# A change to a kernel

A Trainium2 kernel in raw Bass. Each change is traced through the code before it is run; then its result is given, and at the end why.

## The inputs

The reference program's inputs, by name, type and shape:

~~~text
x: float32 [4, 512, 128]
cond_1024: float32 [4, 128]
ctx_1024: float32 [4, 77, 128]
mask_BxS2_bf1: bool [4, 77]
mask_SxS_bk0: bool [512, 512]
L0_xcond_adaLN_W: float32 [128, 1152]
L0_xcond_adaLN_b: float32 [1152]
L0_xcond_norm1_w: float32 [128]
L0_xcond_qkv_W: float32 [128, 384]
L0_xcond_attn_out_W: float32 [128, 128]
L0_xcond_normc_w: float32 [128]
L0_xcond_cq_W: float32 [128, 128]
L0_xcond_ck_W: float32 [128, 128]
L0_xcond_cv_W: float32 [128, 128]
L0_xcond_co_W: float32 [128, 128]
L0_xcond_norm2_w: float32 [128]
L0_xcond_mlp_W1: float32 [128, 512]
L0_xcond_mlp_b1: float32 [512]
L0_xcond_mlp_W2: float32 [512, 128]
L0_xcond_mlp_b2: float32 [128]
L1_xcond_w_ada: float32 [128, 1152]
L1_xcond_b_ada: float32 [1152]
L1_xcond_w_qkv: float32 [128, 384]
L1_xcond_b_qkv: float32 [384]
L1_xcond_w_so: float32 [128, 128]
L1_xcond_b_so: float32 [128]
L1_xcond_w_q: float32 [128, 128]
L1_xcond_b_q: float32 [128]
L1_xcond_w_kv: float32 [128, 256]
L1_xcond_b_kv: float32 [256]
L1_xcond_w_co: float32 [128, 128]
L1_xcond_b_co: float32 [128]
L1_xcond_w_m1: float32 [128, 1024]
L1_xcond_b_m1: float32 [1024]
L1_xcond_w_m2: float32 [512, 128]
L1_xcond_b_m2: float32 [128]
L2_xcond_Wq: float32 [128, 128]
L2_xcond_bq: float32 [128]
L2_xcond_Wkv: float32 [128, 256]
L2_xcond_bkv: float32 [256]
L2_xcond_Wp: float32 [128, 128]
L2_xcond_bp: float32 [128]
L2_xcond_Wss_q: float32 [128, 256]
L2_xcond_bss_q: float32 [256]
L2_xcond_Wss_kv: float32 [128, 256]
L2_xcond_bss_kv: float32 [256]
L3_xcond_ada_w: float32 [128, 768]
L3_xcond_ada_b: float32 [768]
L3_xcond_qkv_w: float32 [128, 384]
L3_xcond_qkv_b: float32 [384]
L3_xcond_self_o_w: float32 [128, 128]
L3_xcond_self_o_b: float32 [128]
L3_xcond_norm2_g: float32 [128]
L3_xcond_norm2_b: float32 [128]
L3_xcond_q_w: float32 [128, 128]
L3_xcond_q_b: float32 [128]
L3_xcond_kv_w: float32 [128, 256]
L3_xcond_kv_b: float32 [256]
L3_xcond_cross_o_w: float32 [128, 128]
L3_xcond_cross_o_b: float32 [128]
L3_xcond_mlp_w1: float32 [128, 512]
L3_xcond_mlp_b1: float32 [512]
L3_xcond_mlp_w2: float32 [512, 128]
L3_xcond_mlp_b2: float32 [128]
~~~

## The kernel

This version passes the check below. Parts that the changes do not touch are left out, as marked.

~~~python
import numpy as np
import concourse.bass as bass
from concourse import mybir
from contextlib import ExitStack
f32, bf16, u8 = mybir.dt.float32, mybir.dt.bfloat16, mybir.dt.uint8
ALU, ACT, AX = mybir.AluOpType, mybir.ActivationFunctionType, mybir.AxisListType
B, L, C, H, D, LC = 4, 512, 128, 16, 8, 77
PT = 128
NT = L // PT
G = 4
ITEMS = B * (H // G)
COMBOS = 6
E2 = 2
ROWS8 = 8
HALF64 = D * ROWS8
# ... lines 16 to 44 left out
    at, n = {}, 0
    for name, k in table:
        at[name] = n
# ... lines 48 to 53 left out
PHASES = [
    dict(ln=0, proj=("L0_xcond_qkv_W", None), kv=True, att=0, rope=True),
    dict(ln=1, post=("L0_xcond_attn_out_W", None, 0), proj=("L0_xcond_cq_W", None), att=1),
    dict(ln=2, post=("L0_xcond_co_W", None, 1),
         mlp=("L0_xcond_mlp_W1", "L0_xcond_mlp_b1", "L0_xcond_mlp_W2", "L0_xcond_mlp_b2", 2, False)),
    dict(ln=3, proj=("L1_xcond_w_qkv", "L1_xcond_b_qkv"), kv=True, att=2, roll=True),
    dict(ln=4, post=("L1_xcond_w_so", "L1_xcond_b_so", 3), proj=("L1_xcond_w_q", "L1_xcond_b_q"), att=3),
    dict(ln=5, post=("L1_xcond_w_co", "L1_xcond_b_co", 4),
         mlp=("L1_xcond_w_m1", "L1_xcond_b_m1", "L1_xcond_w_m2", "L1_xcond_b_m2", 5, True)),
    dict(ln=6, proj=("L2_xcond_Wq", "L2_xcond_bq"), att=4),
    dict(ln=7, post=("L2_xcond_Wp", "L2_xcond_bp", None), proj=("L3_xcond_qkv_w", "L3_xcond_qkv_b"), kv=True,
         att=5),
    dict(ln=8, post=("L3_xcond_self_o_w", "L3_xcond_self_o_b", 6), proj=("L3_xcond_q_w", "L3_xcond_q_b"),
         att=6),
# ... lines 68 to 72 left out
SELF, WINDOW, CROSS = "self", "window", "cross"
ATTS = [dict(kind=SELF, mask=True), dict(kind=CROSS, kc=0, mask=True), dict(kind=WINDOW),
        dict(kind=CROSS, kc=1, topk=True), dict(kind=CROSS, kc=2), dict(kind=SELF), dict(kind=CROSS, kc=3)]
CONTEXT = [("L0_xcond_ck_W", 0, "L0_xcond_cv_W", 0, None, None),
# ... lines 77 to 80 left out
N_ROWS = len(ROWS)
PARTS3 = 3
for a in ATTS:
    a["KT"] = NT if a["kind"] == SELF else 1
    a["KP"] = LC if a["kind"] == CROSS else PT
# ... lines 86 to 91 stand in the diff
M_SLOT = [n - (2 if full(n) else 3) for n in range(N)]
def att(n):
    return ATTS[n // ITEMS]
def sample(n):
    return n // G % B
# ... lines 97 to 102 left out
U0 = running(att(n)["KT"] for n in range(N))
def buffer_total(n, of):
    return sum(of(m) for m in range(n % NQ, n + 1, NQ))
LOADED = [buffer_total(n, lambda m: 16 if att(m)["kind"] == CROSS else 32) for n in range(N)]
MAX_ROWS = [buffer_total(n, lambda m: 64 if att(m)["KT"] > 1 else 0) for n in range(N)]
POST, LN, PROJ, MLP = {}, {}, {}, {}
Q_FIRST = -30
for k, after in enumerate(([1], [2, 3], [4], [5, 6], [7], [8], [9])):
# ... lines 111 to 128 left out
AT_VEC, AT_MOD0, AT_MASKS, AT_TURN_MASKS, AT_MOD, AT_SCALES, AT_BIAS, AT_MASK_ROWS = -29, -27, -20, -13, -11, -11, -3, -2
# ... lines 130 to 137 left out
MLP_NTH = {e: i for i, e in enumerate(in_order(MLP))}
SIDES = {(p, s, side): (PROJ[p, s] + side, side) for p, s in PROJ
         for side in range(2 if PHASES[p].get("kv") else 1)}
SIDE_NTH = {e: i for i, e in enumerate(in_order(SIDES))}
def at(table, q):
# ... lines 143 to 149 stand in the diff
        if 0 <= m < N and M_SLOT[m] == n:
            if full(m):
                out += [(m, 4 * r + 2 * half), (m, 4 * r + 2 * half + 1)]
            elif r % 2 == 0 and half == 0:
                out += [(m, r), (m, r + 1)]
    return out
def next_scores(n, r, half):
    if full(n):
        m, kt = (n, r + 1) if r < 3 else (n + 1, 0)
        return [(m, kt, half)] if m < N else []
    if not 0 <= n + 1 < N:
        return []
    if full(n + 1):
        return [(n + 1, 0, half)] if r == 3 else []
    return [(n + 1, 0, r // 2)] if r % 2 == 0 and half == 0 else []
def max_turn(n, r, half):
    if r == 0 and half == 1 and full(n + 1):
        return n + 1
    if r == 1 and half == 0 and 0 <= n + 2 < N and not full(n + 2):
        return n + 2
    return None
def since(eng, sem, count):
    if count > 0:
        eng.wait_ge(sem, count)
STEPS = [(AT_VEC, "cond"), (AT_MOD0, "scale0"), (AT_MOD0, "rot"), (AT_MASKS, "mask"), (AT_SCALES, "scales"),
         (AT_BIAS, "bias"), (CTN_AT - 3, "cstat"), (CTN_AT, "ctxn")]
# ... lines 176 to 179 left out
PROJ_OF = {PHASES[p]["att"]: p for p in range(len(PHASES)) if "att" in PHASES[p]}
def build(nc, x, ctx_in, mask_kv, mask_ss, ada, wts, vecs, bias_rows, rope, ident_in, select_in, fixed_in,
          minus_in, out):
    stack = ExitStack()
    with stack:
        def sb(name, shape, dt=f32):
            return stack.enter_context(nc.sbuf_tensor(name, shape, dt))
        def sem(name):
            return stack.enter_context(nc.semaphore(name))
        scr_shape = (B, E2, G, E2, D, ROWS8, L)
        q_scr = nc.dram_tensor("q_scr", scr_shape, bf16, kind="Internal").ap()
        k_scr = nc.dram_tensor("k_scr", scr_shape, bf16, kind="Internal").ap()
        kw_scr = nc.dram_tensor("kw_scr", scr_shape, bf16, kind="Internal").ap()
        c_scr = nc.dram_tensor("c_scr", (len(CONTEXT), E2, G, E2, D, ROWS8, B * LC), bf16, kind="Internal").ap()
# ... lines 194 to 200 left out
        SELECT = sb("SELECT", [PT, PARTS3 + N_ROWS])
        ROWSEL = sb("ROWSEL", [PT, N_ROWS], bf16)
        BIAS3 = sb("BIAS3", [PT, C], bf16)
        ONES = sb("ONES", [PT, PT])
        GCOL = sb("GCOL", [C, len(GATES), B])
        GATE = sb("GATE", [PT, len(GATES), B, C])
        SCSH = sb("SCSH", [C, 2, 11, B])
# ... lines 208 to 213 stand in the diff
        KS = sb("KS", [PT, NQ, E2, L], bf16)
        KC = sb("KC", [PT, 2, E2 * G, B * LC], bf16)
        P = sb("P", [PT, 2, G, L])
        UT = sb("UT", [PT, NT, L])
        V = sb("V", [PT, B, NT, H, D + 1])
        VC = sb("VC", [LC, len(CONTEXT), B, H, D + 1])
        OTS = sb("OTS", [PT, 2, L])
        ON = sb("ON", [PT, B, NT, C])
        SHARE = sb("SHARE", [PT, 6144], bf16)
        COS = SHARE[:, 0:1024].bitcast(f32)
# ... lines 224 to 236 stand in the diff
        JUNK = sb("JUNK", [PT, 2, L], bf16)
        MP = sb("MP", [PT, 4, NT, PT], bf16)
        MTS = sb("MTS", [PT, 4, L], bf16)
        MINUS = sb("MINUS", [PT, E2, PT], bf16)
        RC = sb("RC", [PT, 2, NT, G])
# ... lines 242 to 256 left out
        CXT, CZT, CREST = (UF[:, 2 * B * C + i * B * LC:2 * B * C + (i + 1) * B * LC] for i in range(3))
# ... lines 258 to 263 left out
        a_bank = [stack.enter_context(nc.psum_tensor(f"a_bank{i}", [PT, 512], f32)) for i in range(4)]
        d_bank = [stack.enter_context(nc.psum_tensor(f"d_bank{i}", [PT, 512], f32)) for i in range(3)]
        o_bank = stack.enter_context(nc.psum_tensor("o_bank", [PT, 512], f32))
        a_filled, a_drained, d_filled, d_drained = (
            sem(n) for n in ("a_filled", "a_drained", "d_filled", "d_drained"))
        A_OF, D_OF = {}, {}
        a_seen, d_seen = [0], [0]
        def a_new(what):
            A_OF[what] = len(A_OF)
            return A_OF[what]
# ... lines 274 to 276 left out
        def a_next(what):
            assert A_OF[what] == a_seen[0], (what, A_OF[what], a_seen[0])
            a_seen[0] += 1
            return A_OF[what]
        def d_next(what):
            assert D_OF[what] == d_seen[0], (what, D_OF[what], d_seen[0])
            d_seen[0] += 1
            return D_OF[what]
        ld_vec, ld_id, ld_ada0, ld_ada, ld_bias, ld_w0, ld_w1, ld_w2, ld_rope, ld_mask, ld_ctx, ld_minus = (
            sem(f"ld_{n}") for n in ("vec", "id", "ada0", "ada", "bias", "w0", "w1", "w2", "rope", "mask", "ctx",
# ... lines 287 to 293 stand in the diff
        ctx_k_dma = [sem(f"ctx_k_dma{l}") for l in range(len(CONTEXT))]
# ... lines 295 to 301 stand in the diff
        stats_ready, rstd_ready, ctx_rstd = sem("stats_ready"), sem("rstd_ready"), sem("ctx_rstd")
        xn_ready, q_roped, roped_part1, rest1, part2, part3 = (
            sem(n) for n in ("xn_ready", "q_roped", "roped_part1", "rest1", "part2", "part3"))
        mlp_added = [sem(f"mlp_added{s}") for s in range(B)]
        stored = sem("stored")
# ... lines 307 to 314 left out
        def channels(t):
            return t.rearrange("p g e d s t -> (p g e d) s t")
# ... lines 317 to 320 left out
        def _(pe):
            def key_of(n, h):
                e, pr = h % E2, h // E2
                rows = slice(e * HALF64, e * HALF64 + HALF64)
                it, u = sample(n), n % G
                if att(n)["kind"] == CROSS:
                    return KC[rows, att(n)["kc"] % 2, pr * G + u, it * LC:it * LC + LC]
                return KS[rows, n % NQ, pr, :]
            def query_of(n, h):
                e, pr = h % E2, h // E2
                return QS[e * HALF64:e * HALF64 + HALF64, n % NQ, pr, :]
            def m_scores(n, c):
                kind = att(n)["kind"]
                if c == 0:
                    pe.wait_ge(loaded[n % NQ], LOADED[n])
                    if kind == CROSS and n % ITEMS == 0:
                        pe.wait_ge(kc_loaded[att(n)["kc"]], 16)
                    if n == ITEMS:
                        pe.wait_ge(ld_minus, 16)
                i = d_new(("m", n, c))
                since(pe, d_drained, i - 2)
                o = d_bank[i % 3]
                if kind == SELF:
                    qt, h = divmod(c, G)
                    mm = pe.matmul(o[:, :], query_of(n, h)[:, qt * PT:qt * PT + PT], key_of(n, h),
                                   start=True, stop=True)
                elif kind == WINDOW:
                    for t in range(NT):
                        w = slice(t * PT, t * PT + PT)
                        mm = pe.matmul(o[:, w], query_of(n, c)[:, w], key_of(n, c)[:, w], start=True, stop=True)
                else:
                    for j in range(G):
                        qt, h = c // 2 * 2 + j // 2, j % 2 * 2 + c % 2
                        mm = pe.matmul(o[:, j * PT:j * PT + LC], query_of(n, h)[:, qt * PT:qt * PT + PT],
                                       key_of(n, h), start=True, stop=True)
                mm.then_inc(d_filled, 1)
            def turn_max(n):
                pe.wait_ge(max_split, n + 1)
                i = a_new(("max", n))
                since(pe, a_drained, i - 3)
                for qt in range(NT):
                    mm = pe.transpose(a_bank[i % 4][:, :].bitcast(bf16)[:, qt * PT:qt * PT + PT],
                                      MP[:, n % 4, qt, :], IDB[:, :])
                mm.then_inc(a_filled, 1)
            def t_scores(n, kt, pr):
                a = att(n)
# ... lines 367 to 372 stand in the diff
                        pe.wait_ge(a_drained, A_OF["max", n] + 1)
                    if topk:
                        pe.wait_ge(rest_marked, 4 * (n - TOPK0 + 1))
                i = a_new(("t", n, kt, 2 * pr))
                a_new(("t", n, kt, 2 * pr + 1))
                since(pe, a_drained, i - 2)
                for e in range(E2):
                    h = 2 * pr + e
                    o = a_bank[(i + e) % 4][0:KP, :]
                    if kind == WINDOW:
                        for t in range(NT):
                            w = slice(t * PT, t * PT + PT)
                            mm = pe.matmul(o[:, w], key_of(n, h)[:, w], query_of(n, h)[:, w],
                                           start=(t == 0), stop=False)
                    elif kind == CROSS:
                        mm = pe.matmul(o, key_of(n, h), query_of(n, h), start=True, stop=False)
                    else:
                        mm = pe.matmul(o, key_of(n, h)[:, kt * PT:kt * PT + PT], query_of(n, h), start=True,
# ... lines 391 to 396 stand in the diff
                        rows = slice(e * HALF64, e * HALF64 + HALF64)
                        mm = pe.matmul(o, MINUS[rows, pr, 0:KP], MTS[rows, n % 4, :], start=False, stop=not topk)
                        if not topk:
# ... lines 400 to 408 stand in the diff
                            mm = pe.matmul(o[:, qt * PT:qt * PT + PT], REST[:, n % 4, c, j, :], IDNEG[:, :],
                                           start=False, stop=(qt == NT - 1))
                        mm.then_inc(a_filled, 1)
            def value_of(n, h, t):
                it, head = sample(n), n % G * G + h
                if att(n)["kind"] == CROSS:
                    return VC[:, att(n)["kc"], it, head, :]
                return V[:, it, t, head, :]
            def pv(n, kt):
                a = att(n)
                KT, KP, kind = a["KT"], a["KP"], a["kind"]
                i = U0[n] + kt
                pe.wait_ge(a_drained, A_OF["t", n, kt, G - 1] + 1)
                if kt == 0:
                    since(pe, ot_copied, n)
                for t in range(NT if kind == WINDOW else 1):
                    w = slice(t * PT, t * PT + PT) if kind == WINDOW else slice(0, L)
                    for h in range(G):
                        mm = pe.matmul(o_bank[32 * h:32 * h + D + 1, w], value_of(n, h, t if kind == WINDOW else kt),
                                       P[0:KP, i % 2, h, w], start=(kt == 0), stop=(kt == KT - 1),
                                       tile_position=(0, 32 * h))
                mm.then_inc(pv_done, 1)
            def turn_out(n):
                pe.wait_ge(ot_copied, n + 1)
                i = d_new(("out", n))
                since(pe, d_drained, i - 2)
                for qt in range(NT):
                    mm = pe.transpose(d_bank[i % 3][:, qt * PT:qt * PT + PT], OTS[:, n % 2, qt * PT:qt * PT + PT],
                                      IDF[:, :])
                mm.then_inc(d_filled, 1)
            def slot(n, r, half):
                for m, c in chunks(n, r, half):
                    m_scores(m, c)
                for m, kt, pr in next_scores(n, r, half):
                    t_scores(m, kt, pr)
                if half and (r == 1 if not full(n) else True) and 0 <= n < N:
                    pv(n, r if full(n) else 0)
                m = max_turn(n, r, half)
                if m is not None:
                    turn_max(m)
                if half and r == 3 and 0 <= n < N and not full(n):
                    turn_out(n)
                if half and r == 1 and full(n - 1):
                    turn_out(n - 1)
            def turn_on(p, s):
                i = a_new(("on", p, s))
                pe.wait_ge(d_drained, D_OF["out", ITEMS * PHASES[p - 1]["att"] + G * s + G - 1] + 1)
                since(pe, a_drained, i - 3)
                for t in range(NT):
                    mm = pe.transpose(a_bank[i % 4][:, t * PT:t * PT + PT], ON[:, s, t, :], IDF[:, :])
                mm.then_inc(a_filled, 1)
            def bias_to(o, what, tokens, columns):
                sel = ROWSEL[:, BIAS_AT[what]:BIAS_AT[what] + 1].broadcast_to([PT, tokens])
                src = BIAS3[:, None, :].broadcast_to([PT, columns // C, C])
                pe.matmul(o, sel, src, start=True, stop=False)
            def project_out(p, s):
                name, bias, _ = PHASES[p]["post"]
                w_ready(pe, name)
                pe.wait_ge(a_drained, A_OF["on", p, s] + 1)
                i = d_new(("post", p, s))
                since(pe, d_drained, i - 2)
                o = d_bank[i % 3]
                if bias:
                    bias_to(o[:, :], (bias, 0), PT, L)
                for t in range(NT):
                    mm = pe.matmul(o[:, t * C:t * C + C], OT_[:, POST_NTH[p, s] % 2, t * PT:t * PT + PT], wt(name),
                                   start=not bias, stop=not bias or t == NT - 1)
                mm.then_inc(d_filled, 1)
            def turn_xn(p, s):
                pe.wait_ge(xn_ready, LN_NTH[p, s] + 1)
                i = a_new(("xn", p, s))
                since(pe, a_drained, i - 3)
                for t in range(NT):
                    mm = pe.transpose(a_bank[i % 4][:, t * PT:t * PT + PT], XN[:, LN_NTH[p, s] % 2, t, :], IDF[:, :])
                mm.then_inc(a_filled, 1)
            def h_of(p, s):
                off = SHIFT if PHASES[p].get("roll") else 0
                return HT[:, LN_NTH[p, s] % 2, off:off + L]
            def project(p, s, side):
                name, _ = PHASES[p]["proj"]
                w_ready(pe, name)
                pe.wait_ge(a_drained, A_OF["xn", p, s] + 1)
                if PHASES[p].get("rope"):
                    pe.wait_ge(set_dve, DVES["rot"])
                    for w, what in ((wt(name, side), "side"), (WROT[:, side, :], "rot")):
                        i = d_new((what, p, s, side))
                        since(pe, d_drained, i - 2)
                        pe.matmul(d_bank[i % 3][:, :], w, h_of(p, s), start=True, stop=True).then_inc(d_filled, 1)
                else:
                    i = a_new(("side", p, s, side))
                    since(pe, a_drained, i - 3)
                    pe.matmul(a_bank[i % 4][:, :], wt(name, side), h_of(p, s), start=True, stop=True
                              ).then_inc(a_filled, 1)
            def project_v(p, s):
                name, bias = PHASES[p]["proj"]
                i = a_new(("v", p, s))
                since(pe, a_drained, i - 3)
# ... lines 506 to 512 left out
            def up(p, s, c, ring):
                w1 = PHASES[p]["mlp"][0]
                w_ready(pe, w1)
                pe.wait_ge(a_drained, A_OF["xn", p, s] + 1)
                if ring == "a":
                    i = a_new(("up", p, s, c))
                    since(pe, a_drained, i - 3)
                    pe.matmul(a_bank[i % 4][:, :], wt(w1, c), h_of(p, s), start=True, stop=True
                              ).then_inc(a_filled, 1)
                else:
                    i = d_new(("up", p, s, c))
                    since(pe, d_drained, i - 2)
                    pe.matmul(d_bank[i % 3][:, :], wt(w1, NT + c), h_of(p, s), start=True, stop=True
                              ).then_inc(d_filled, 1)
            def down(p, s, half):
# ... lines 528 to 531 left out
                else:
                    pe.wait_ge(a_drained, A_OF["up", p, s, NT - 1] + 1)
                i = d_new(("down", p, s, half))
                since(pe, d_drained, i - 2)
# ... lines 536 to 543 left out
            def turn_context(src, what):
                i = a_new((what,))
                since(pe, a_drained, i - 3)
# ... lines 547 to 549 left out
            def context_key(l):
                kw, kc, _, _, _, _ = CONTEXT[l]
                w_ready(pe, kw)
                src = CZT if l == 2 else CXT
                pe.wait_ge(a_drained, A_OF["czt" if l == 2 else "cxt",] + 1)
                i = a_new(("ctx_k", l))
                since(pe, a_drained, i - 3)
                pe.matmul(a_bank[i % 4][:, 0:B * LC], wt(kw, kc), src, start=True, stop=True).then_inc(a_filled, 1)
            def context_value(l):
                _, _, vw, vc, _, vb = CONTEXT[l]
                w_ready(pe, vw)
                src = CZT if l == 2 else CXT
                i = a_new(("ctx_v", l))
                since(pe, a_drained, i - 3)
# ... lines 564 to 570 left out
            def modulation(what, those):
                i = d_new((what,))
                since(pe, d_drained, i - 2)
# ... lines 574 to 578 left out
            def setup(q):
# ... lines 580 to 594 left out
                if q == AT_TURN_MASKS:
                    pe.wait_ge(set_dve, DVES["mask"])
                    for kt in range(NT):
                        i = a_new(("mask", kt))
                        since(pe, a_drained, i - 3)
# ... lines 600 to 603 left out
                for n, g in enumerate(GATE_AT):
                    if q == g + 1:
# ... lines 606 to 608 left out
                        since(pe, a_drained, i - 3)
# ... lines 610 to 617 left out
                for l, c in enumerate(CTX_AT):
                    if q == c:
                        if l == 1:
                            pe.wait_ge(set_dve, DVES["bias"])
# ... lines 622 to 661 left out
        def _(act):
            ACT_ID, ACT_EXP = ACT.Identity, ACT.Exp
            act.preload_act_table(ACT_EXP)
            heads = E2 * G * E2
            for s in range(B):
                for f, scr in enumerate((q_scr, k_scr, kw_scr)):
                    act.dma_start(rows_of(scr[s])[:, :, MAXR:ROWS8, :],
                                  fixed[f][None].broadcast_to([heads, D, MAXP, L])).then_inc(rows_fixed[s], 16)
            act.dma_start(c_scr.rearrange("l p g e d s t -> (l p g e) d s t")[:, :, MAXR:ROWS8, :],
                          fixed[1][None, :, :, 0:B * LC].broadcast_to([len(CONTEXT) * heads, D, MAXP, B * LC])
                          ).then_inc(crows_fixed, 16)
# ... lines 673 to 687 left out
            def copy_out(n):
                act.wait_ge(pv_done, U0[n] + att(n)["KT"])
                if n >= 2:
                    act.wait_ge(d_filled, D_OF["out", n - 2] + 1)
                act.activation(OTS[:, n % 2, :], o_bank[:, :], ACT.Copy).then_inc(ot_copied, 1)
            def slot(n, r, half):
                if r == 0 and half == 0 and full(n - 1):
                    copy_out(n - 1)
                for m, kt, pr in next_scores(n, r, half):
                    exps(m, kt, pr)
                m = max_turn(n, r, half)
                if m is not None:
                    copy_max(m)
                if half and r == 1 and 0 <= n < N and not full(n):
                    copy_out(n)
            def copy_on(p, s):
# ... lines 704 to 708 left out
                o = a_bank[i % 4]
                if PHASES[p - 1].get("roll"):
                    act.activation(OT_[:, j % 2, SHIFT:L], o[:, 0:L - SHIFT], ACT.Copy)
                    act.activation(OT_[:, j % 2, 0:SHIFT], o[:, L - SHIFT:L], ACT.Copy).then_inc(a_drained, 1)
                else:
                    act.activation(OT_[:, j % 2, :], o[:, :], ACT.Copy).then_inc(a_drained, 1)
            def h_free(p, s):
                ph = PHASES[p]
                if "mlp" in ph:
                    if ph["mlp"][5]:
                        act.wait_ge(d_filled, D_OF["up", p, s, NT - 1] + 1)
                    else:
                        act.wait_ge(a_filled, A_OF["up", p, s, NT - 1] + 1)
                elif ph.get("kv"):
                    act.wait_ge(a_filled, A_OF["v", p, s] + 1)
                else:
                    act.wait_ge(a_filled, A_OF["side", p, s, 0] + 1)
            def scaled(p, s):
# ... lines 727 to 733 left out
                if PHASES[p].get("roll"):
                    act.activation(HT[:, j % 2, L:L + SHIFT], a_bank[i % 4][:, 0:SHIFT], ACT_ID, scale=sc, bias=sh)
                act.activation(HT[:, j % 2, 0:L], a_bank[i % 4][:, :], ACT_ID, scale=sc, bias=sh
                               ).then_inc(a_drained, 1)
            def first_part(p, s, side):
# ... lines 739 to 760 stand in the diff
                    act.wait_ge(filled, FILLS["V"])
                act.wait_ge(a_filled, i + 1)
                act.activation(V[:, s, :, :, 0:D].rearrange("p t h d -> p (t h) d"),
                               a_bank[i % 4][:, :].rearrange("p (h d) -> p h d", d=D), ACT.Copy
                               ).then_inc(a_drained, 1)
            def mlp(p, s):
# ... lines 767 to 772 left out
                for c in range(NT):
                    i = a_next(("up", p, s, c))
                    act.wait_ge(a_filled, i + 1)
                    act.activation(UT[:, c, :], a_bank[i % 4][:, :], ACT.Silu if glu else ACT.Gelu_apprx_tanh,
                                   bias=col(b1, c)).then_inc(a_drained, 1)
            def setup(q):
                if q == AT_VEC:
                    i = a_next(("vec",))
                    act.wait_ge(a_filled, i + 1)
                    act.activation(COL[:, :], a_bank[i % 4][:, 0:N_VEC], ACT.Copy).then_inc(a_drained, 1)
# ... lines 783 to 785 left out
                if q == AT_TURN_MASKS:
                    for kt in range(NT):
                        i = a_next(("mask", kt))
                        act.wait_ge(a_filled, i + 1)
                        act.activation(MASKT[:, kt, :], a_bank[i % 4][:, :].bitcast(bf16)[:, 0:L], ACT.Copy
                                       ).then_inc(a_drained, 1)
                for n, g in enumerate(GATE_AT):
                    if q == g + 1:
                        i = a_next(("gate", n))
                        act.wait_ge(a_filled, i + 1)
                        act.activation(GATE[:, n, :, :], a_bank[i % 4][:, :].rearrange("p (b c) -> p b c", b=B),
                                       ACT.Copy).then_inc(a_drained, 1)
                if q == CTX_AT[0] - 2:
                    i = a_next(("cxt",))
                    act.wait_ge(a_filled, i + 1)
                    act.activation(CXT, a_bank[i % 4][:, 0:B * LC], ACT.Copy).then_inc(a_drained, 1)
# ... lines 802 to 809 left out
                for l, c in enumerate(CTX_AT):
                    kb = CONTEXT[l][4]
                    if q == c:
# ... lines 813 to 818 left out
                        kw = {"bias": col(kb)} if kb else {}
                        o = a_bank[i % 4][:, 0:B * LC]
                        act.activation(CPARTS[l % 2][:, 0], o, ACT_ID if kb else ACT.Copy, **kw)
                        act.activation(CREST, o, ACT_ID if kb else ACT.Copy, **kw).then_inc(a_drained, 1)
# ... lines 823 to 830 left out
                    if q == c + 2:
                        act.wait_ge(set_dve, DVES[f"rest_{l}"])
                        act.activation(CPARTS[l % 2][:, 1], CREST, ACT.Copy).then_inc(ctx_part2, 1)
# ... lines 834 to 860 left out
        def _(dve):
# ... lines 862 to 866 left out
            def reduce(n, c):
                a, u = att(n), n % 4
                kind = a["kind"]
# ... lines 870 to 897 left out
            def top16(n, c):
# ... lines 899 to 901 left out
                if not i0:
                    dve.wait_ge(a_filled, A_OF["gate", len(GATES) - 1] + 1)
# ... lines 904 to 953 left out
            def post(p, s):
# ... lines 955 to 961 left out
                else:
                    dve.wait_ge(a_drained, A_OF["gate", gate] + 1)
                    dve.tensor_tensor(TMP[:, :, :], ps, GATE[:, gate, s, :][:, None, :].broadcast_to([PT, NT, C]),
# ... lines 965 to 977 left out
            def normalise(p, s):
# ... lines 979 to 981 left out
                if i >= 2:
                    dve.wait_ge(a_filled, A_OF[("xn",) + in_order(LN)[i - 2]] + 1)
                for t in range(NT):
                    mm = dve.tensor_scalar(XN[:, j, t, :], X[:, s, t, :], MV[:, j, t, 0:1], RSTD[:, j, t:t + 1],
                                           ALU.subtract, ALU.mult)
                mm.then_inc(xn_ready, 1)
            def turn_by_rope(p, s, side):
                j = SIDE_NTH[p, s, side]
                dve.wait_ge(ld_rope, 16)
                since(dve, part3, j - 1)
# ... lines 992 to 994 left out
                dve.tensor_tensor(RA[:, j % 2, :], d_bank[i % 3][:, :], COS, ALU.mult).then_inc(d_drained, 1)
                i = d_next(("rot", p, s, side))
                since(dve, q_roped, j)
                dve.wait_ge(d_filled, i + 1)
                dve.tensor_tensor(tmp, d_bank[i % 3][:, :], SIN, ALU.mult).then_inc(d_drained, 1)
                dve.wait_ge(d_drained, i + 1)
                dve.tensor_tensor(RA[:, j % 2, :], RA[:, j % 2, :], tmp, ALU.add).then_inc(q_roped, 1)
            def rest_one(p, s, side):
                j = SIDE_NTH[p, s, side]
                if PHASES[p].get("rope"):
# ... lines 1005 to 1016 stand in the diff
                for c in range(NT):
                    i = d_next(("up", p, s, c))
                    dve.wait_ge(a_drained, A_OF["up", p, s, c] + 1)
                    dve.wait_ge(d_filled, i + 1)
                    dve.scalar_tensor_tensor(out=UT[:, c, :], in0=d_bank[i % 3][:, :], scalar=col(b1, NT + c),
                                             in1=UT[:, c, :], op0=ALU.add, op1=ALU.mult).then_inc(d_drained, 1)
            def mlp_add(p, s, half):
                gate = PHASES[p]["mlp"][4]
                i = d_next(("down", p, s, half))
                w = slice(2 * half, 2 * half + 2)
                dve.wait_ge(d_filled, i + 1)
                dve.wait_ge(a_drained, A_OF["gate", gate] + 1)
                ps = d_bank[i % 3][:, 0:2 * C].rearrange("p (t c) -> p t c", t=2)
                dve.tensor_tensor(TMP[:, w, :], ps, GATE[:, gate, s, :][:, None, :].broadcast_to([PT, 2, C]),
# ... lines 1031 to 1038 left out
            def put(src, kind, ln, ada_name, chunk, bias_name, plus=0.0):
                return dve.tensor_scalar(SCSH[:, kind, ln, :], src[:, ADA_AT[ada_name] + chunk, :],
                                         col(bias_name, chunk), plus, ALU.add, ALU.add)
            def layer0_scale(src, j, w):
                put(src, 1, j, "L0_xcond_adaLN_W", 3 * j, "L0_xcond_adaLN_b")
                link(put(src, 0, j, "L0_xcond_adaLN_W", 3 * j + 1, "L0_xcond_adaLN_b", 1.0))
                return dve.tensor_scalar(SCSH[:, 0, j, :], SCSH[:, 0, j, :], col(w), None, ALU.mult)
            def scales():
# ... lines 1047 to 1066 left out
                dve.tensor_copy(SCSH[:, 0, 8, :], col("L3_xcond_norm2_g").broadcast_to([C, B]))
                link(dve.tensor_copy(SCSH[:, 1, 8, :], col("L3_xcond_norm2_b").broadcast_to([C, B])))
                dve.sem_inc(d_drained, 1)
                dve.sem_inc(set_dve, 1)
            def bias_parts():
                dve.wait_ge(ld_bias, 64)
                dve.tensor_copy(ROWSEL[:, :], SELECT[:, PARTS3:PARTS3 + N_ROWS])
                link(dve.tensor_copy(BPART[:, :], BRAW[:, :]))
                link(dve.tensor_tensor(BREST[:, :], BRAW[:, :], BPART[:, :], ALU.subtract))
                link(dve.tensor_scalar(BRAW[:, :], BPART[:, :], SELECT[:, 0:1], None, ALU.mult))
                link(dve.tensor_copy(BPART[:, :], BREST[:, :]))
                link(dve.tensor_tensor(BREST[:, :], BREST[:, :], BPART[:, :], ALU.subtract))
# ... lines 1079 to 1082 left out
            def diag(n):
                if n >= 2:
                    dve.wait_ge(a_filled, A_OF["gate", n - 2] + 1)
                dve.tensor_tensor(DIAG[:, n % 2, :, :], IDF[:, None, :].broadcast_to([C, B, C]),
                                  GCOL[:, n, :][:, :, None].broadcast_to([C, B, C]), ALU.mult).then_inc(set_dve, 1)
# ... lines 1088 to 1094 left out
            def normalise_context():
                dve.wait_ge(ctx_rstd, 1)
                for b in range(B):
                    mm = dve.tensor_scalar(CTN[:, b, :], CTX[:, b, :], CMV[0:LC, b, 0:1], CRSTD[0:LC, b:b + 1],
                                           ALU.subtract, ALU.mult)
                mm.then_inc(set_dve, 1)
            def setup(q):
                if q == AT_VEC:
# ... lines 1103 to 1108 stand in the diff
                    link(dve.reciprocal(COND[:, 1, :], COND[:, 1, :]))
                    dve.tensor_tensor(COND[:, 2, :], cond, COND[:, 1, :], ALU.mult).then_inc(set_dve, 1)
                if q == AT_MOD0:
                    i = d_next(("mod0",))
                    dve.wait_ge(d_filled, i + 1)
# ... lines 1114 to 1138 left out
                for l, c in enumerate(CTX_AT):
                    if q == c + 1:
                        dve.wait_ge(a_drained, A_OF["ctx_k", l] + 1)
                        dve.tensor_tensor(CREST, CREST, CPARTS[l % 2][:, 0], ALU.subtract).then_inc(set_dve, 1)
                    if q == c + 3:
                        dve.wait_ge(ctx_part2, l + 1)
                        dve.tensor_tensor(CPARTS[l % 2][:, 2], CREST, CPARTS[l % 2][:, 1], ALU.subtract
                                          ).then_inc(set_dve, 1)
            def job(q):
# ... lines 1148 to 1151 left out
                for p, s in at(PROJ, q):
                    if PHASES[p].get("rope"):
# ... lines 1154 to 1187 left out
        def _(pool):
# ... lines 1189 to 1201 left out
            def mark(n, c):
                u = n % 4
                if c == 0:
                    pool.wait_ge(a_filled, A_OF["t", n - 4, att(n - 4)["KT"] - 1, G - 1] + 1)
                pool.wait_ge(top_marked, 4 * (n - TOPK0) + c + 1)
                pool.tensor_scalar(REST[:, u, c, :, :], TK[:, c, :, :], LOW, None, ALU.is_gt).then_inc(rest_marked, 1)
            def split(n):
                u = n % 4
                if not att(n).get("topk"):
                    pool.wait_ge(d_drained, D_OF["m", n, att(n)["CM"] - 1] + 1)
                if n == 0:
                    pool.wait_ge(filled, FILLS["HALF"])
                if n >= 4:
                    pool.wait_ge(a_filled, A_OF["max", n - 4] + 1)
# ... lines 1216 to 1219 left out
                pool.tensor_tensor(parts[:, 1], mx, parts[:, 0], ALU.subtract).then_inc(max_split, 1)
# ... lines 1221 to 1234 left out
            def inverse_root(var, dst, tmp, half, eps):
                link(pool.tensor_scalar(tmp, var, eps, None, ALU.add))
                return pool.tensor_tensor(dst, tmp, half, ALU.pow)
            def job(q):
# ... lines 1239 to 1242 left out
                for p, s in at(LN, q):
                    i = LN_NTH[p, s]
                    pool.wait_ge(stats_ready, i + 1)
                    since(pool, xn_ready, i - 1)
# ... lines 1247 to 1253 left out
        def _(sp):
            sp.dma_start(VROW[0:N_VEC, :], vecs).then_inc(ld_vec, 16)
            sp.dma_start(IDF[:, :], ident_in).then_inc(ld_id, 16)
# ... lines 1257 to 1261 left out
            sp.dma_start(MKU, mask_kv.rearrange("b k -> (b k)")[None, :].broadcast_to([2, B * LC])
# ... lines 1263 to 1271 left out
            for i in range(PARTS3):
                sp.dma_start(BRAW[i * N_ROWS:(i + 1) * N_ROWS, :], bias_rows).then_inc(ld_bias, 16)
            sp.dma_start(W[:, N_W0:N_WTS, :], wts[:, N_W0:N_WTS, :]).then_inc(ld_w2, 16)
            RUNS = {0: [(0, 3, None), (3, 2, None), (5, 1, None)],
                    1: [(0, 3, 0), (3, 2, 1), (5, 1, 2)]}
            def write_parts(p, s, side):
                j = SIDE_NTH[p, s, side]
# ... lines 1279 to 1287 stand in the diff
                if n >= NQ:
                    sp.wait_ge(a_filled, A_OF["t", n - NQ, att(n - NQ)["KT"] - 1, G - 1] + 1)
                if u == 0:
                    for side in range(1 if kind == CROSS else 2):
                        b, count = written(p, s, side)
                        sp.wait_ge(parts_written[b], count)
# ... lines 1294 to 1297 left out
                if kind != CROSS:
                    scr = kw_scr if kind == WINDOW else k_scr
                    sp.dma_start(KS[:, n % NQ, :, :], scr[s, :, u].rearrange("p e d s t -> (e d s) p t")
                                 ).then_inc(loaded[n % NQ], 16)
            def max_to_q(n):
                sp.wait_ge(a_drained, A_OF["max", n] + 1)
                for e in range(E2):
                    for pr in range(E2):
                        i = e * HALF64 + pr * MAXP
                        sp.dma_start(QS[e * HALF64 + MAXR:e * HALF64 + ROWS8, n % NQ, pr, :], MTS[i:i + MAXP, n % 4, :]
                                     ).then_inc(max_rows[n % NQ], 16)
            def keys(l):
# ... lines 1310 to 1315 stand in the diff
                    sp.dma_start(rows_of(c_scr[0])[:, 1, MAXR:ROWS8, :].rearrange("n r k -> r n k"),
                                 MROW[:, :, :].rearrange("r b k -> r (b k)")[:, None, :].broadcast_to(
                                     [2, E2 * G * E2, B * LC])).then_inc(mask_rows, 16)
                for l, c in enumerate(CTX_AT):
                    if q == c + 4:
                        sp.wait_ge(set_dve, DVES[f"part3_{l}"])
                        for first, n, one in RUNS[1]:
                            sp.dma_start(channels(c_scr[l])[:, first:first + n, :],
                                         CPARTS[l % 2][:, one:one + 1].broadcast_to([C, n, B * LC])
                                         ).then_inc(ctx_k_dma[l], 16)
                if q == CTX_AT[0] + 6:
                    sp.wait_ge(ctx_k_dma[0], 48)
                    sp.wait_ge(mask_rows, 16)
# ... lines 1329 to 1334 left out
                for l, k in ((2, 1), (3, 3)):
                    if q == 4 * ITEMS * (k + 1) + 2:
                        sp.wait_ge(a_filled, A_OF["t", ITEMS * (k + 1) - 1, 0, G - 1] + 1)
                        keys(l)
            def job(q):
                for p, s in at(PROJ, q - 4):
                    write_parts(p, s, 0)
                for p, s in at(PROJ, q - 5):
                    if PHASES[p].get("kv"):
                        write_parts(p, s, 1)
            for q in range(Q_FIRST, Q_LAST):
# ... lines 1346 to 1349 left out
                if r == 1 and full(n + 1):
# ... lines 1351 to 1357 left out
def by_pairs(w):
    order = [g * G + p * E2 + e for p in range(E2) for g in range(G) for e in range(E2)]
# ... lines 1360 to 1397 left out
    for pr in range(E2):
# ... lines 1399 to 1419 left out
~~~

## The check

Each version is built for the chip and then run in the instruction-level simulator with its race detector on. The run must end, and the outputs must be finite and agree with the reference within bounds. A version can fail by a data race, a semaphore race, a deadlock, NaN or inf, wrong values, a read of memory that it has not written, or a refusal by the build. The simulator fills memory that was never written with NaN and refuses most reads of bytes that still belong to an earlier tile. The race detector takes semaphore waits and drains, with what follows from them, as order. Queue order serves between TensorE's matmuls and transposes, except in the row-tile case below; on another engine it does not order a compute instruction's write after an earlier compute instruction's read, whatever the distance. It also counts as data races, when nothing orders them, two engines on one PSUM bank and 32-partition quadrant, reads included; two matmuls from different row tiles of one tiling mode into one bank and quadrant; and two Pool instructions in which different Q7 cores both read or both write the same 16 partitions, the cores being counted from each operand's start partition. A wait on an engine's compute instruction covers its earlier compute instructions. Most reads of SBUF or PSUM bytes last written under another tensor's name are refused, padding included.

## Change 1, to the kernel above

~~~diff
--- before.py
+++ after.py
@@ -86,6 +86,7 @@
     a["CM"] = NT * G if a["kind"] == SELF else 4
 N = ITEMS * len(ATTS)
 NQ = 6
+NP = 3
 TOPK0 = ITEMS * 3
 def full(n):
     return 0 <= n < N and ATTS[n // ITEMS]["KT"] > 1
@@ -143,7 +144,7 @@
     return [e for e in in_order(table) if table[e] == q]
 def written(p, s, side):
     i = SIDE_NTH[p, s, side]
-    return i % 4, 48 * (i // 4 + 1)
+    return i % NP, 48 * (i // NP + 1)
 def chunks(n, r, half):
     out = []
     for m in (n + 2, n + 3):
@@ -208,6 +209,7 @@
         IDF = sb("IDF", [PT, PT])
         IDB = sb("IDB", [PT, PT], bf16)
         IDNEG = sb("IDNEG", [PT, PT], bf16)
+        IDX = sb("IDX", [PT, PT], bf16)
         MROW = sb("MROW", [2, B, LC], bf16)
         WROT = sb("WROT", [C, 2, C])
         QS = sb("QS", [PT, NQ, E2, L], bf16)
@@ -224,13 +226,14 @@
         SIN = SHARE[:, 1024:2048].bitcast(f32)
         MASKN = SHARE[:, 2048:4096].rearrange("p (t k) -> p t k", t=NT)
         MASKT = SHARE[:, 4096:6144].rearrange("p (t k) -> p t k", t=NT)
+        MASKX = sb("MASKX", [PT, NT, L], bf16)
         REST = SHARE[:, 0:4 * NT * G * LC].rearrange("p (u t h k) -> p u t h k", u=4, t=NT, h=G)
         XN = sb("XN", [PT, 2, NT, C])
         HT = sb("HT", [C, 2, L + SHIFT])
         OT_ = sb("OT_", [C, 2, L])
         TMP = sb("TMP", [PT, NT, C])
         RA = sb("RA", [C, 2, L])
-        PARTS = sb("PARTS", [C, 4, PARTS3, L], bf16)
+        PARTS = sb("PARTS", [C, NP, PARTS3, L], bf16)
         V8 = sb("V8", [PT, 4, NT, G, 8])
         V8B = sb("V8B", [PT, 2, G, 8])
         TK = sb("TK", [PT, NT, G, LC])
@@ -287,7 +290,7 @@
                                      "minus"))
         ld_x = [sem(f"ld_x{s}") for s in range(B)]
         rows_fixed = [sem(f"rows_fixed{s}") for s in range(B)]
-        crows_fixed, mask_rows = sem("crows_fixed"), sem("mask_rows")
+        crows_fixed, mask_rows, mask_swapped = sem("crows_fixed"), sem("mask_rows"), sem("mask_swapped")
         filled, cond_exp, set_dve, dve_step, pool_step = (
             sem(n) for n in ("filled", "cond_exp", "set_dve", "dve_step", "pool_step"))
         ctx_part2 = sem("ctx_part2")
@@ -295,7 +298,7 @@
         kc_loaded = [sem(f"kc_loaded{l}") for l in range(len(CONTEXT))]
         loaded = [sem(f"loaded{b}") for b in range(NQ)]
         max_rows = [sem(f"max_rows{b}") for b in range(NQ)]
-        parts_written = [sem(f"parts_written{b}") for b in range(4)]
+        parts_written = [sem(f"parts_written{b}") for b in range(NP)]
         max_split, rest_marked, top_found, top_marked = (
             sem(n) for n in ("max_split", "rest_marked", "top_found", "top_marked"))
         pv_done, ot_copied, o_inverted = sem("pv_done"), sem("ot_copied"), sem("o_inverted")
@@ -367,6 +370,8 @@
                 kind, KP = a["kind"], a["KP"]
                 masked, topk = a.get("mask") and kind == SELF, a.get("topk")
                 if kt == 0 and pr == 0:
+                    if n == 0:
+                        pe.wait_ge(mask_swapped, 32)
                     if kind == SELF:
                         pe.wait_ge(max_rows[n % NQ], MAX_ROWS[n])
                     else:
@@ -391,6 +396,14 @@
                                        stop=not masked)
                         if not masked:
                             mm.then_inc(a_filled, 1)
+                if masked:
+                    for ident, mask in ((IDB, MASKT), (IDX, MASKX)):
+                        for e in range(E2):
+                            rows = slice(e * HALF64, e * HALF64 + HALF64)
+                            mm = pe.matmul(a_bank[(i + e) % 4][:, :], ident[rows, :], mask[rows, kt, :],
+                                           start=False, stop=ident is IDX)
+                            if ident is IDX:
+                                mm.then_inc(a_filled, 1)
                 for e in range(E2):
                     o = a_bank[(i + e) % 4][0:KP, :]
                     if kind != SELF:
@@ -400,9 +413,6 @@
                             mm.then_inc(a_filled, 1)
                 for e in range(E2):
                     o = a_bank[(i + e) % 4][0:KP, :]
-                    if masked:
-                        mm = pe.matmul(o, IDB[:, :], MASKT[:, kt, :], start=False, stop=True)
-                        mm.then_inc(a_filled, 1)
                     if topk:
                         for qt in range(NT):
                             c, j = qt // 2 * 2 + e, qt % 2 * 2 + pr
@@ -739,22 +749,22 @@
                 ph = PHASES[p]
                 bias = ph["proj"][1]
                 j = SIDE_NTH[p, s, side]
-                since(act, parts_written[j % 4], 48 * (j // 4))
+                since(act, parts_written[j % NP], 48 * (j // NP))
                 since(act, part3, j - 1)
                 if ph.get("rope"):
                     act.wait_ge(q_roped, j + 1)
-                    act.activation(PARTS[:, j % 4, 0, :], RA[:, j % 2, :], ACT.Copy).then_inc(roped_part1, 1)
+                    act.activation(PARTS[:, j % NP, 0, :], RA[:, j % 2, :], ACT.Copy).then_inc(roped_part1, 1)
                     return
                 i = a_next(("side", p, s, side))
                 act.wait_ge(a_filled, i + 1)
                 kw = {"bias": col(bias, side)} if bias else {}
-                act.activation(PARTS[:, j % 4, 0, :], a_bank[i % 4][:, :], ACT_ID if bias else ACT.Copy, **kw)
+                act.activation(PARTS[:, j % NP, 0, :], a_bank[i % 4][:, :], ACT_ID if bias else ACT.Copy, **kw)
                 act.activation(RA[:, j % 2, :], a_bank[i % 4][:, :], ACT_ID if bias else ACT.Copy, **kw
                                ).then_inc(a_drained, 1)
             def second_part(p, s, side):
                 j = SIDE_NTH[p, s, side]
                 act.wait_ge(rest1, j + 1)
-                act.activation(PARTS[:, j % 4, 1, :], RA[:, j % 2, :], ACT.Copy).then_inc(part2, 1)
+                act.activation(PARTS[:, j % NP, 1, :], RA[:, j % 2, :], ACT.Copy).then_inc(part2, 1)
             def copy_v(p, s):
                 i = a_next(("v", p, s))
                 if p == 0 and s == 0:
@@ -1005,12 +1015,12 @@
                     dve.wait_ge(roped_part1, j + 1)
                 else:
                     dve.wait_ge(a_drained, A_OF["side", p, s, side] + 1)
-                dve.tensor_tensor(RA[:, j % 2, :], RA[:, j % 2, :], PARTS[:, j % 4, 0, :], ALU.subtract
+                dve.tensor_tensor(RA[:, j % 2, :], RA[:, j % 2, :], PARTS[:, j % NP, 0, :], ALU.subtract
                                   ).then_inc(rest1, 1)
             def third_part(p, s, side):
                 j = SIDE_NTH[p, s, side]
                 dve.wait_ge(part2, j + 1)
-                dve.tensor_tensor(PARTS[:, j % 4, 2, :], RA[:, j % 2, :], PARTS[:, j % 4, 1, :], ALU.subtract
+                dve.tensor_tensor(PARTS[:, j % NP, 2, :], RA[:, j % 2, :], PARTS[:, j % NP, 1, :], ALU.subtract
                                   ).then_inc(part3, 1)
             def glu(p, s):
                 b1 = PHASES[p]["mlp"][1]
@@ -1103,6 +1113,9 @@
                     dve.wait_ge(ld_id, 16)
                     dve.tensor_copy(IDB[:, :], IDF[:, :])
                     dve.tensor_scalar(IDNEG[:, :], IDF[:, :], NEG, None, ALU.mult)
+                    for e in range(E2):
+                        dve.tensor_copy(IDX[:, e * HALF64:e * HALF64 + HALF64],
+                                        IDF[:, (1 - e) * HALF64:(1 - e) * HALF64 + HALF64])
                     dve.wait_ge(cond_exp, 1)
                     dve.tensor_copy(COND[:, 0, :], cond)
                     link(dve.tensor_scalar(COND[:, 1, :], COND[:, 1, :], 1.0, None, ALU.add))
@@ -1279,9 +1292,9 @@
                 dst = (kw_scr if PHASES[p].get("roll") else k_scr) if side else q_scr
                 sp.wait_ge(part3, j + 1)
                 for first, n, one in RUNS[side]:
-                    src = PARTS[:, j % 4, 0:n, :] if one is None else PARTS[:, j % 4, one:one + 1, :].broadcast_to(
+                    src = PARTS[:, j % NP, 0:n, :] if one is None else PARTS[:, j % NP, one:one + 1, :].broadcast_to(
                         [C, n, L])
-                    sp.dma_start(channels(dst[s])[:, first:first + n, :], src).then_inc(parts_written[j % 4], 16)
+                    sp.dma_start(channels(dst[s])[:, first:first + n, :], src).then_inc(parts_written[j % NP], 16)
             def load(n):
                 k, s, u = n // ITEMS, sample(n), n % G
                 p, kind = PROJ_OF[k], att(n)["kind"]
@@ -1310,6 +1323,12 @@
                 sp.dma_start(KC[:, l % 2, :, :], c_scr[l].rearrange("p g e d s k -> (e d s) (p g) k")
                              ).then_inc(kc_loaded[l], 16)
             def setup(q):
+                if q == AT_TURN_MASKS + 1:
+                    sp.wait_ge(a_drained, A_OF["mask", NT - 1] + 1)
+                    for e in range(E2):
+                        sp.dma_start(MASKX[e * HALF64:e * HALF64 + HALF64, :, :],
+                                     MASKT[(1 - e) * HALF64:(1 - e) * HALF64 + HALF64, :, :]
+                                     ).then_inc(mask_swapped, 16)
                 if q == AT_MASK_ROWS:
                     sp.wait_ge(crows_fixed, 16)
                     sp.wait_ge(set_dve, DVES["mask"])
~~~

### Trace

1. Hunks in order.
   - `NP = 3` is added.
   - `written` takes its slot and count from `NP`.
   - `IDX` [128,128] bf16 and `MASKX` [128,4,512] bf16 are allocated.
   - `PARTS` goes from 4 slots to 3.
   - Semaphore `mask_swapped` is added, and `parts_written` goes from four to three.
   - `t_scores` waits on `mask_swapped` at n=0. The masked product becomes two K=64 passes per bank, and the old K=128 matmul goes.
   - `first_part`, `second_part`, `rest_one`, `third_part` and `write_parts` index `j % NP`.
   - VectorE builds `IDX` at `AT_VEC`.
   - SP copies `MASKT` to `MASKX` with its halves swapped at `AT_TURN_MASKS + 1`.

2. Does the ring of three keep counts consistent? `write_parts` loops over `RUNS[side]`, three DMAs of 16, so 48 per entry.
   - j=0: slot 0, ACT waits for 0, `written` gives 48.
   - j=3: slot 0, ACT waits for 48*(3//3)=48, `written` gives 96.
   - j=7: slot 1, ACT waits for 96, which is j=1 and j=4 complete.
   - For the last j the formula is the same: all j//3 earlier entries of that slot.

   The next batch on a semaphore needs `sp.wait_ge(part3, j + 1)`. That follows ACT's wait for the previous full 48, so two batches are never in flight on one semaphore. The Trainium skill's DMA page warns that intermediate counts say nothing. Every wait here is for a full multiple of 48, so no partial count is accepted.

3. Are slot contents protected? DMA reads of slot j-3 finish before `first_part(j)` writes part 0. Part 1 is later on ACT. Part 2 on VectorE follows `part2 >= j+1`, hence that ACT wait. The VectorE reads of parts 0 and 1 of j-3 precede `part3 >= j-2`, which SP waited for before those DMAs. No unordered write remains.

4. Can the shorter ring deadlock? `first_part(j)` now needs the DMAs of j-3. It already has `since(act, part3, j - 1)`, which requires third_part(j-2) to be complete, so the `part3 >= j-2` needed by `write_parts(j-3)` is met without new compute. Only SP's position matters: writes are issued at PROJ+4 for side 0 and PROJ+5 for side 1.
   - With attention running, a sample spans four items, and `q == 4 * ITEMS * (k + 1) + 2` shows four steps per item, so 16 steps per sample. The write of (s,0) at +4 would come well before the next sample's side 1 if projections keep that pace.
   - The PROJ table and the ACT job order are left out, so the exact preamble spacing cannot be checked. No printed line forms a cycle.

5. Is the split product right? For half e, `IDB[rows, :]` has ones at column m=k, k in half e, so half e of the output receives `MASKT` half e. `IDX[:, 0:64]` is `IDF[:, 64:128]` and the reverse, so `IDX[k, m]` is 1 where m is k moved by 64. Take e=0, k=5: m=69, and `MASKX[5]` is copied from `MASKT[69]`. Output row 69 gets `MASKT[69]`. Take e=1, k=64: m=0, `MASKX[64]` is `MASKT[0]`. Each output row receives its mask once, and the other terms are zero times the same finite-or-not values that the old identity also multiplied by zero. The sum is unchanged.

6. Row tiles and banks: do two row tiles meet in one bank? Scores for h=2pr+e use rows e*64 and write `a_bank[(i+e) % 4]`. Both mask passes use the same `rows` and the same bank. So bank i%4 sees only rows 0..63 and bank (i+1)%4 only rows 64..127 within this call. The Trainium skill's PSUM page forbids different row tiles in one bank at once; that is avoided. For i=4 the earlier users of banks 0 and 1 are entries 0 and 1, and `since(pe, a_drained, i - 2)` requires 2 drained. With an odd start, i=5 needs 3, so entries 1 and 2 are gone. The ring order thus protects a bank that changes its half between calls.

7. Accumulation: the score matmul has `start=True`, and both mask passes have `start=False`, over the same whole bank and all 128 output partitions. Columns are 512 fp32, one bank. The bits are set everywhere by the first write, so later passes add. `stop` is true only on the `IDX` pass.

8. `a_filled` counts: masked SELF has `stop=not masked`, so the first loop does not increment. The `IDX` pass increments once for e=0 then once for e=1, two per call as before. The increment for bank i is on its last matmul; the e=1 matmul after it goes to another bank, so an early ACT read of bank i meets no write. The Trainium skill's TensorE page states that matmuls complete in program order, even in different row tiles. The closing loop has no branch left for masked SELF, so nothing increments twice.

9. `IDX` producer: VectorE copies follow `dve.wait_ge(ld_id, 16)`. Fp32 to bf16 in SBUF, all 128 partitions from 0, is a legal copy. They precede the `set_dve` increment of the COND product and later ones. PE at `AT_TURN_MASKS` waits for `DVES["mask"]`, a later VectorE increment, before any attention matmul. That covers both copies. The writes touch two disjoint column halves, with no neighbour reading them.

10. `MASKX` producer: SP waits for `A_OF["mask", NT - 1] + 1`, on the ACT activation that writes `MASKT[:, 3, :]`; the earlier three are covered. PE has been built before SP, so the key exists. Each DMA moves 64 partitions by 2048 contiguous bf16, and partition is dim 0 on both sides. The two together write all 128 partitions. Each adds 16; PE waits for 32. The first masked call is `next_scores(-1, 3, 0)` giving (0,0,0), where kt=0 and pr=0, so the wait precedes every `MASKX` read.

11. Can the DMA's read of `MASKT` meet the later `REST` writes in `SHARE`? `REST` spans 4*4*4*77=4928 elements and `MASKT` starts at 4096, so they overlap. Pool's `mark` first waits for the `a_filled` of t n-4 = 44, a PE increment after the `mask_swapped` wait and all masked matmuls. Ordered.

12. Does SP's new wait at q=-12 stall a cycle? It needs ACT's step -13, which needs PE's transposes after `DVES["mask"]` from q=-20. A cycle would need ACT at or before -13 to wait for an SP action at or after -12, such as a `parts_written` for j=3 in phase 0. Those PROJ positions are left out; nothing printed gives such a pair. PE's wait near q=-1 is far behind SP's issue.

13. Space: `MASKX` adds 4096 B, `IDX` 256 B, and `PARTS` loses 3072 B, so net +1280 B per partition. `W` and others are left out, so the total cannot be formed. The semaphore count is unchanged: one added, one removed.

14. Weighing: the riskiest new access is the `MASKX` read by half-height matmuls. It is closed by `pe.wait_ge(mask_swapped, 32)` and by each bank receiving only one half. What remains is unseen preamble pacing for the three-slot ring, and 1280 more bytes. The forecast is a pass.

Verdict before the run: it passes the check (chance of passing: 80 in 100).

### Result

The version passed the check. It also gave the right result on a Trainium2 chip.

## Why change 1 passed

A near version failed with a data race:

~~~text
PsumBankConflict: PSUM bank conflict (core 0): PE WRITE(a_bank3) and the earlier PE WRITE(a_bank3) both use PSUM bank 3, partitions 0-31, and nothing orders them: the earlier instruction is PE instruction #109 and engine PE is only synchronized with PE instructions through #104. PSUM collision: two Tensor Engine matmuls from different row tiles (stationary operands at SBUF partitions 64 and 0, tiling mode 64x128) write the same PSUM bank quadrant (partitions 0-127 and 0-127) without ordering. The PE array runs different row tiles of one tiling mode concurrently; on trn2 this is NRT error 1004 (PSUM_COLLISION) at 4 or more fp32 columns per matmul and silently wrong sums at 1-2 columns.
[cut]
~~~

From that version to this one (the hunks that bear on the fault; 11 others are left out):

~~~diff
--- before.py
+++ after.py
@@ -209,4 +210,5 @@
         IDB = sb("IDB", [PT, PT], bf16)
         IDNEG = sb("IDNEG", [PT, PT], bf16)
+        IDX = sb("IDX", [PT, PT], bf16)
         MROW = sb("MROW", [2, B, LC], bf16)
         WROT = sb("WROT", [C, 2, C])
@@ -225,4 +227,5 @@
         MASKN = SHARE[:, 2048:4096].rearrange("p (t k) -> p t k", t=NT)
         MASKT = SHARE[:, 4096:6144].rearrange("p (t k) -> p t k", t=NT)
+        MASKX = sb("MASKX", [PT, NT, L], bf16)
         REST = SHARE[:, 0:4 * NT * G * LC].rearrange("p (u t h k) -> p u t h k", u=4, t=NT, h=G)
         XN = sb("XN", [PT, 2, NT, C])
@@ -363,17 +366,11 @@
                                       MP[:, n % 4, qt, :], IDB[:, :])
                 mm.then_inc(a_filled, 1)
-            def mask_half(n, kt, pr, second):
-                i = A_OF["t", n, kt, 2 * pr]
-                for e in range(E2):
-                    rows = slice(e * HALF64, e * HALF64 + HALF64)
-                    o = a_bank[(i + (1 - e if second else e)) % 4]
-                    mm = pe.matmul(o[:, :], IDB[rows, :], MASKT[rows, kt, :], start=False, stop=second)
-                    if second:
-                        mm.then_inc(a_filled, 1)
-            def t_scores(n, kt, pr, mask_later=False):
+            def t_scores(n, kt, pr):
                 a = att(n)
                 kind, KP = a["kind"], a["KP"]
                 masked, topk = a.get("mask") and kind == SELF, a.get("topk")
                 if kt == 0 and pr == 0:
+                    if n == 0:
+                        pe.wait_ge(mask_swapped, 32)
                     if kind == SELF:
                         pe.wait_ge(max_rows[n % NQ], MAX_ROWS[n])
@@ -400,4 +397,12 @@
                         if not masked:
                             mm.then_inc(a_filled, 1)
+                if masked:
+                    for ident, mask in ((IDB, MASKT), (IDX, MASKX)):
+                        for e in range(E2):
+                            rows = slice(e * HALF64, e * HALF64 + HALF64)
+                            mm = pe.matmul(a_bank[(i + e) % 4][:, :], ident[rows, :], mask[rows, kt, :],
+                                           start=False, stop=ident is IDX)
+                            if ident is IDX:
+                                mm.then_inc(a_filled, 1)
                 for e in range(E2):
                     o = a_bank[(i + e) % 4][0:KP, :]
@@ -409,7 +414,4 @@
                 for e in range(E2):
                     o = a_bank[(i + e) % 4][0:KP, :]
-                    if masked and not mask_later:
-                        mm = pe.matmul(o, IDB[:, :], MASKT[:, kt, :], start=False, stop=True)
-                        mm.then_inc(a_filled, 1)
                     if topk:
                         for qt in range(NT):
@@ -446,18 +448,8 @@
                 mm.then_inc(d_filled, 1)
             def slot(n, r, half):
-                maxima, scores = chunks(n, r, half), next_scores(n, r, half)
-                if scores and att(scores[0][0])["kind"] == SELF and att(scores[0][0]).get("mask") and maxima and full(
-                        maxima[0][0]):
-                    (m, kt, pr), = scores
-                    t_scores(m, kt, pr, mask_later=True)
-                    mask_half(m, kt, pr, False)
-                    for j, c in maxima:
-                        m_scores(j, c)
-                    mask_half(m, kt, pr, True)
-                else:
-                    for m, c in maxima:
-                        m_scores(m, c)
-                    for m, kt, pr in scores:
-                        t_scores(m, kt, pr)
+                for m, c in chunks(n, r, half):
+                    m_scores(m, c)
+                for m, kt, pr in next_scores(n, r, half):
+                    t_scores(m, kt, pr)
                 if half and (r == 1 if not full(n) else True) and 0 <= n < N:
                     pv(n, r if full(n) else 0)
~~~

The risk is the mask, which is now added by K=64 matmuls. Each half of the contraction sits in its own row tile, and every bank, with its 128 output rows, needs mask rows from both halves.

`pe.matmul(a_bank[(i + e) % 4][:, :], ident[rows, :], mask[rows, kt, :]` keeps bank and rows on the same `e`. The scores of head `2 * pr + e` use those rows and that bank too, so each open bank sees one row tile. `IDX` and `MASKX` make this possible: the swapped copy puts the other half's mask under the same partitions. `pe.wait_ge(mask_swapped, 32)` guards that copy, and `since(pe, a_drained, i - 2)` orders a bank's reuse.

The near version had no swapped copy. `mask_half` wrote `a_bank[(i + (1 - e if second else e)) % 4]`, so its second pass sent partitions 64–127 into bank i and 0–63 into bank i+1. The message reports exactly that: stationary operands at partitions 64 and 0, both writing a_bank3, with PE synchronized with PE only through #104. The earlier write is likely a score or a first mask pass. The `m_scores` matmuls between went to `d_bank` and did not order PE after that earlier write.

The rule is in the message and on the Trainium skill's PSUM page: different row tiles may not access one bank at the same time.

The trace in hindsight. The forecast was right. Step 6 decided it: it matched bank and `rows` for the scores and both mask passes, and checked reuse through `a_drained`. Step 5 showed that the swapped copies still give each row its mask once. Steps 4 and 12 rested partly on left-out job positions, and step 13 on left-out allocations; the pass settles that the build fits and that nothing deadlocks in the simulator, and the chip run gave the right result.

To carry over. When a full-height accumulation is split into half-height matmuls, list for each PSUM bank the start partition of every stationary operand written into it while the group is open.
